# A change to a kernel

A Trainium2 kernel in raw Bass. Each change is traced through the code before it is run; then its result is given, and at the end why.

## The inputs

From the reference program:

~~~python
kernel_name = 'mk_lm_tower_d1_tok_ids2048_r4_6b1248'
_drawn_inputs = setup_inputs
def setup_inputs(seed: int=0):
    np.random.seed(seed)
    _w = jnp.asarray
    def _rec_inputs():
        import jax
        import jax.numpy as jnp
        _rk = jax.random.key(seed)
        x = jax.random.randint(jax.random.fold_in(_rk, 1), (4, 1024), 0, 168, jnp.int32)
        return x
    x = _rec_inputs()
    def _L0_tok_setup():
        import jax, jax.numpy as jnp
        import numpy as np
        NUM_SLOTS = 168
        NUM_CATS = 512
        BATCH, SEQ = (128, 200)
        key = jax.random.key(seed)
        k1, k2 = jax.random.split(key)
        inputs_hour = jax.random.randint(k1, (BATCH, SEQ), 0, NUM_SLOTS)
        catid_time_matrix = jax.random.normal(k2, (NUM_SLOTS, NUM_CATS), dtype=jnp.float32)
        return {'inputs_hour': inputs_hour, 'catid_time_matrix': catid_time_matrix}
    _L0_tok_all = _L0_tok_setup()
    _L0_tok_in = {k: v for k, v in _L0_tok_all.items() if k in ('catid_time_matrix',)}
    del _L0_tok_all
    def _L0_attn_setup():
        import jax, jax.numpy as jnp
        import numpy as np
        import math
        NUM_HEADS = 16
        key = jax.random.key(seed)
        ks = jax.random.split(key, 5)
        B, S, D = (2, 512, 512)
        scale = 1.0 / math.sqrt(D)
        return {'x': jax.random.normal(ks[0], (B, S, D), dtype=jnp.float32), 'Wq': jax.random.normal(ks[1], (D, D), dtype=jnp.float32) * scale, 'Wk': jax.random.normal(ks[2], (D, D), dtype=jnp.float32) * scale, 'Wv': jax.random.normal(ks[3], (D, D), dtype=jnp.float32) * scale, 'Wp': jax.random.normal(ks[4], (D, D), dtype=jnp.float32) * scale}
    _L0_attn_all = _L0_attn_setup()
    _L0_attn_in = {k: v for k, v in _L0_attn_all.items() if k in ('Wq', 'Wk', 'Wv', 'Wp')}
    del _L0_attn_all
    def _L0_ffn_setup():
        import jax, jax.numpy as jnp
        import numpy as np
        B, S, D_IN, D_OUT = (4, 512, 512, 512)
        EPS = 1e-10
        key = jax.random.key(seed)
        kx, kw, kb = jax.random.split(key, 3)
        x = jax.random.normal(kx, (B, S, D_IN), dtype=jnp.float32)
        weight = jax.random.normal(kw, (D_OUT, D_IN), dtype=jnp.float32) * 0.02
        bias = jax.random.normal(kb, (D_OUT,), dtype=jnp.float32) * 0.02
        return {'x': x, 'weight': weight, 'bias': bias}
    _L0_ffn_all = _L0_ffn_setup()
    _L0_ffn_in = {k: v for k, v in _L0_ffn_all.items() if k in ('weight', 'bias')}
    del _L0_ffn_all
    return {'x': x, 'L0_tok_catid_time_matrix': _L0_tok_in['catid_time_matrix'], 'L0_attn_Wq': _L0_attn_in['Wq'], 'L0_attn_Wk': _L0_attn_in['Wk'], 'L0_attn_Wv': _L0_attn_in['Wv'], 'L0_attn_Wp': _L0_attn_in['Wp'], 'L0_ffn_weight': _L0_ffn_in['weight'], 'L0_ffn_bias': _L0_ffn_in['bias']}
def setup_inputs(seed=0):
    import zlib
    import numpy as np
    out = dict(_drawn_inputs(seed))
    spreads = {}
    factors = {}
    for name, (base, spread) in spreads.items():
        noise = np.random.default_rng([zlib.crc32(name.encode()), seed]).standard_normal(out[name].shape)
        drawn = base * np.exp(spread * noise) if base else spread * noise
        out[name] = jnp.asarray(drawn.astype(out[name].dtype))
    for name, factor in factors.items():
        out[name] = (out[name] * factor).astype(out[name].dtype)
    return out
~~~

## The kernel

This version passes the check below. Parts that the changes do not touch are left out, as marked.

~~~python
from contextlib import ExitStack
import concourse.bass as bass
from concourse import mybir
ALU = mybir.AluOpType
ACT = mybir.ActivationFunctionType
AX = mybir.AxisListType
F32 = mybir.dt.float32
F16 = mybir.dt.float16
BF16 = mybir.dt.bfloat16
I32 = mybir.dt.int32
U32 = mybir.dt.uint32
ABSMAX = bass.bass_isa.ReduceOp.absmax
RADD = bass.bass_isa.ReduceOp.add
P = 128
LN_EPS = 1e-5
QUANT_EPS = 1e-10
NEG = -1e30
EXPONENT = 0x7F800000
X_SCALE = 1024.0
def lm_tower_kernel(nc, ids, table, wq_t, wk_t, wv_t, wp_t, wf_t, bias, out, probs_dram):
    B, S = ids.shape
    T, D = table.shape
    H = 16
    HD = D // H
    TB = T - P
    NT = B * S // P
    TPB = S // P
    PAIRS = NT // 2
    KC = D // P
    HG = 3
    NG = -(-H // HG)
    SLOTS = 2 * NG
    UH = 4
    GU = H // UH
# ... lines 35 to 37 left out
    LW, LT, LA = 1, 3, 4
    O_AT = (LA + NG - 1, LA + NG + 1)
    OT_AT = O_AT[1] + 1
    OL_AT = OT_AT + 1
    H_AT = {OL_AT + 1: range(0, 6), OL_AT + 2: range(6, 12)}
    N_AT = OL_AT + 3
    ST_AT = N_AT + 1
    XN_AT = ST_AT + 1
    XT_AT = XN_AT + 1
    XL_AT = XT_AT + 1
    Y_AT = {XL_AT + 1: range(0, 2), XL_AT + 2: range(2, 8)}
    B_AT = XL_AT + 1
    OUT_AT = XL_AT + 3
    BY_DVE = (5,)
    WP_AT, WF_AT = (0, 6), (0, 8)
    MASK_AT = ((1, 0), (1, 2), (2, 0))
    COUNTS_AHEAD = 12
    G_AT = (7, 10, 11, 11)
    PEELED = 3
    INV_SQRT = float(HD) ** -0.5
    ctx = ExitStack()
    with ctx:
        def sb(name, shape, dt):
            return ctx.enter_context(nc.sbuf_tensor(name, shape, dt))
        def sem(name):
            return ctx.enter_context(nc.semaphore(name))
        def pb(name):
            return ctx.enter_context(nc.psum_tensor(name, [P, 512], F32))
        tbl = sb("tbl", [P, 2, D], F32)
        wq = sb("wq", [P, KC, D], F32)
        wk = sb("wk", [P, KC, D], F32)
        wv = sb("wv", [P, KC, D], F32)
        wp = sb("wp", [P, KC, D], F32)
# ... lines 71 to 91 left out
        amax = sb("amax", [P, 4, 2], F32)
# ... lines 93 to 97 left out
        up = sb("up", [P, 4], F32)
# ... lines 99 to 103 left out
        khi = sb("khi", [P, KC, T], F16)
        klo = sb("klo", [P, KC, T], F16)
        kstack = sb("kstack", [P, H, T], F16)
        v_a = sb("v_a", [P, H, V1], F32)
        v_b = sb("v_b", [TB, H, V1], F32)
        v_rest = sb("v_rest", [HG * TB, NG, HG * V1], F32)
        wp_s = wq
        packed = ids_row[:].bitcast(F16).rearrange("p (w c n) -> p w c n", w=4, c=KC)
        wp_hi, wp_lo, wneg, wtern = (packed[:, i] for i in range(4))
        wabs = sb("wabs", [P, 1], F32)
        wsum = sb("wsum", [P, 1], F32)
        thr = sb("thr", [P, 4], F32)
        oh_row = sb("oh_row", [P, 2, B * S], F16)
# ... lines 117 to 121 left out
        NW, NWT = 3, 3
# ... lines 123 to 126 left out
        W = sb("W", [P, NW, HG, T], F32)
        WC = sb("WC", [P, NW, HG * T], F32)
        WT = sb("WT", [P, NWT, 4, P], F32)
# ... lines 130 to 133 left out
        o_hi, o_lo, x_hi, x_lo = (parts[:, i] for i in range(4))
# ... lines 135 to 144 left out
        sc = [pb("sc0"), pb("sc1")]
        ring = [pb("ring0"), pb("ring1")]
        av = [pb("av0"), pb("av1")]
        tl = [pb("tl0"), pb("tl1")]
        s_tbl, s_ids_row, s_ids_col, s_bias = sem("tbl_in"), sem("ids_row_in"), sem("ids_col_in"), sem("bias_in")
        s_wq, s_wk, s_wv, s_wp, s_wf = (sem(f"w{n}_in") for n in "qkvpf")
        s_const, s_zero, s_nmax, s_exp0, s_rsum = (sem(n) for n in ("const_set", "zero_set", "nmax_set", "exp0_done", "rsum_set"))
        s_probs, s_pdram, s_st0, s_var0, s_rstd0, s_lnt = (sem(n) for n in ("probs_set", "probs_stored", "st0_set", "var0_set", "rstd0_set", "lnt_set"))
        s_lntt_ps, s_lntt, s_q_ps, s_k_ps, s_v_ps = (sem(n) for n in ("lntT_psum", "lntT_set", "q_psum", "k_psum", "v_psum"))
        s_amax, s_gmax, s_kmax, s_up, s_downs, s_down = (sem(n) for n in ("amax_set", "gmax_set", "kmax_set", "up_set", "downs_set", "down_set"))
        s_qs, s_qhi, s_qlo = (sem(n) for n in ("qs_set", "qhi_set", "qlo_set"))
        s_ks, s_khi, s_klo, s_kst = (sem(n) for n in ("ks_set", "khi_set", "klo_set", "kstack_in"))
        s_va, s_vb, s_vrest = (sem(n) for n in ("va_set", "vb_set", "vrest_in"))
        s_wps, s_wphi, s_wplo = (sem(n) for n in ("wps_set", "wphi_set", "wplo_set"))
        s_wabs, s_wsum, s_thr, s_wneg, s_wtern = (sem(n) for n in ("wabs_set", "wsum_set", "thr_set", "wneg_set", "wtern_set"))
        s_ohrow, s_ohcol, s_ohsum, s_cnt_ps, s_cnt, s_mask = (sem(n) for n in ("ohrow_set", "ohcol_set", "ohsum_set", "count_psum", "count_set", "mask_set"))
        s_ring_in, s_ring_out = sem("ring_filled"), sem("ring_evacuated")
        s_score, s_nb, s_e = (sem(n) for n in ("scores_ready", "shift_ready", "exp_ready"))
        s_wpool, s_wdve = sem("weighted_by_pool"), sem("weighted_by_dve")
        s_q4 = [sem(f"q4_in{u}") for u in range(GU)]
        s_av, s_now, s_mnow = sem("attended"), sem("count_now_set"), sem("mask_now_set")
        s_rden, s_o, s_ot, s_ohi, s_olo = (sem(n) for n in ("rden_set", "o_ready", "oT_psum", "ohi_ready", "olo_ready"))
        s_h, s_h2, s_st, s_mv, s_vs, s_rstd, s_h2b = (sem(n) for n in ("h_psum", "h2_ready", "stats_ready", "meanvar_ready", "varscaled", "rstd_ready", "h2b_ready"))
        s_xn, s_xt, s_xhi, s_xlo, s_y, s_out = (sem(n) for n in ("xn_ready", "xT_psum", "xhi_ready", "xlo_ready", "y_psum", "out_ready"))
# ... lines 169 to 171 left out
        ids_flat = ids.rearrange("b s -> (b s)")
        def known(p):
            return p.__class__ is int
        def group_behind(p, j, lag):
            back = (j - lag) // SLOTS
            q, jj = p + back, (j - lag) % SLOTS
            if known(p) and not 0 <= q < PAIRS:
                return None
            return q, jj
        def tile_behind(p, j, at):
            if (j - at) % NG:
                return None
            d = (j - at) // NG
            q, s = p + d // 2, d % 2
            if known(p) and not 0 <= q < PAIRS:
                return None
            return q, s
        def gkey(p, j, more=0):
            return p * SLOTS + (j + more)
        def nkey(p, s, more=0):
            return p * 2 + (s + more)
        def wait(eng, s, value):
            if not known(value) or value > 0:
                eng.wait_ge(s, value)
        assert all(G_AT[u] > NG + (UH * u + UH - 1) // HG - 1 for u in range(GU))
        def units_after(j):
            return [u for u in range(GU) if G_AT[u] == j]
        def by_dve(jj):
            return jj % NG in BY_DVE
        DVE_SLOTS = [jj for jj in range(SLOTS) if by_dve(jj)]
        POOL_SLOTS = [jj for jj in range(SLOTS) if not by_dve(jj)]
        def wait_weighted(eng, q, jj):
            if by_dve(jj):
                eng.wait_ge(s_wdve, (q * len(DVE_SLOTS) + (DVE_SLOTS.index(jj) + 1)) * 2)
            else:
                eng.wait_ge(s_wpool, (q * len(POOL_SLOTS) + (POOL_SLOTS.index(jj) + 1)) * 2)
# ... lines 208 to 211 left out
        PER_PAIR = len(uses)
        def ring_index(p, kind, i):
            if known(p) and p < 0:
                return i
            at = uses.index((kind, i))
            if known(p) and p >= PAIRS - 1:
                lost = (GU if p == PAIRS else 0) + sum(k == "g" for k, _ in uses[:at]) * (p == PAIRS - 1)
                return GU - LT + PER_PAIR * p + at - lost
            return p * PER_PAIR + (GU - LT + at)
        def ring_bank(kind, i):
            return (GU - LT + uses.index((kind, i))) % 2
        def ring_of_group(p, j):
            return ring_index(p + (j + LT) // SLOTS, "t", (j + LT) % SLOTS)
        assert PER_PAIR % 2 == 0
        def bank_at(p, kind, i):
            if known(p):
                return ring[ring_index(p, kind, i) % 2]
            return ring[ring_bank(kind, i)]
        def weight(eng, ops, q, jj, c, done):
            n = len(heads[jj % NG])
            eng.wait_ge(s_e, gkey(q, jj, 1))
            if not known(q) or gkey(q, jj) >= NW:
                eng.wait_ge(s_ring_in, ring_of_group(q + (jj - NW) // SLOTS, (jj - NW) % SLOTS) + 1)
            w = W[:, jj % NW, 0:n, :]
            wide = WC[:, jj % NW, 0:n * P].rearrange("p (a t) -> p a t", a=n)
            rest = WC[:, jj % NW, n * P:n * T].rearrange("p (a t) -> p a t", a=n)
            ops.tensor_tensor(wide, w[:, :, 0:P], c[:, :, 0:P].to_broadcast([P, n, P]), ALU.mult).then_inc(done, 1)
            ops.tensor_tensor(rest, w[:, :, P:T], c[:, :, P:T].to_broadcast([P, n, TB]), ALU.mult).then_inc(done, 1)
        block = ctx.enter_context(nc.Block())
        @block.sync
        def _(sp):
            sp.dma_start(tbl[:, 0, :], table[0:P, :]).then_inc(s_tbl, 16)
            sp.dma_start(tbl[0:TB, 1, :], table[P:T, :]).then_inc(s_tbl, 16)
            sp.dma_start(ids_col[:], ids_flat.rearrange("(n p) -> p n", p=P), allow_slow_non_contiguous=True).then_inc(s_ids_col, 16)
            sp.dma_start(wk[:], wk_t.rearrange("(c p) n -> p c n", p=P)).then_inc(s_wk, 16)
            sp.dma_start(ids_row[:], ids_flat.rearrange("(a n) -> a n", a=1).to_broadcast([P, B * S])).then_inc(s_ids_row, 16)
            sp.dma_start(wq[:], wq_t.rearrange("(c p) n -> p c n", p=P)).then_inc(s_wq, 16)
            sp.dma_start(wv[:], wv_t.rearrange("(c p) n -> p c n", p=P)).then_inc(s_wv, 16)
            sp.wait_ge(s_probs, 2)
            sp.dma_start(probs_rows[0:P, :], probs[:, 0, :]).then_inc(s_pdram, 16)
            sp.dma_start(probs_rows[P:T, :], probs[0:TB, 1, :]).then_inc(s_pdram, 16)
            sp.dma_start(wp[:], wp_t.rearrange("(c p) n -> p c n", p=P)).then_inc(s_wp, 16)
            sp.dma_start(wf[:], wf_t.rearrange("(c p) n -> p c n", p=P)).then_inc(s_wf, 16)
            sp.dma_start(bias_b[:], bias.rearrange("(a d) -> a d", a=1).to_broadcast([P, D])).then_inc(s_bias, 16)
            sp.wait_ge(s_khi, 1)
            for r in (0, 1):
                for a in range(4):
                    sp.dma_start(kstack[HD * r:HD * r + HD, a::4, :], khi[HD * a:HD * a + HD, :, :]).then_inc(s_kst, 16)
            sp.wait_ge(s_klo, 1)
            for r in (2, 3):
                for a in range(4):
                    sp.dma_start(kstack[HD * r:HD * r + HD, a::4, :], klo[HD * a:HD * a + HD, :, :]).then_inc(s_kst, 16)
            sp.wait_ge(s_vb, 2)
            sp.wait_ge(s_zero, 2)
            for a in range(HG):
                n = len(range(a, H, HG))
                sp.dma_start(v_rest[TB * a:TB * a + TB, 0:n, V1 * a:V1 * a + V1], v_b[:, a::HG, :]).then_inc(s_vrest, 16)
            def spread(p, u):
                for odd in range(2):
                    for half in range(2):
                        sp.dma_start(q4[64 * half:64 * half + 64, UH * u + odd:UH * u + UH:2, :],
                                     qx[64 * odd:64 * odd + 64, u, :, :]).then_inc(s_q4[u], 16)
            for u in range(GU):
                sp.wait_ge(s_ring_out, u + 1)
                spread(0, u)
            def body(p):
                for j in range(SLOTS):
                    if not known(p) or p < PAIRS - 1:
                        for u in units_after(j):
                            sp.wait_ge(s_ring_out, ring_index(p, "g", u) + 1)
                            spread(p, u)
                    if (t := tile_behind(p, j, OUT_AT)) is not None:
                        q, s = t
                        sp.wait_ge(s_out, nkey(q, s, 1))
                        sp.dma_start(out_rows[bass.ds(q * (2 * P) + s * P, P), :], y[:, s, :]).then_inc(s_store[s], 16)
            for p in range(PEELED):
                body(p)
            with sp.Fori(PEELED, PAIRS - 1) as p:
                body(p)
            body(PAIRS - 1)
            body(PAIRS)
            body(PAIRS + 1)
            for s in range(2):
                sp.wait_ge(s_store[s], 16 * PAIRS)
        @block.gpsimd
        def _(pool):
# ... lines 298 to 302 left out
            nc.gpsimd.memset(ident16[:], 0.0).then_inc(s_const, 1)
            nc.gpsimd.memset(tri[:], 1.0).then_inc(s_const, 1)
            nc.gpsimd.memset(neg_half[:], -0.5).then_inc(s_const, 1)
            pool.wait_ge(s_const, 6)
            nc.gpsimd.affine_select(out=ident[:], in_=ident[:], compare_op=ALU.not_equal, fill=1.0, base=0,
                                    pattern=[[-1, P]], channel_multiplier=1).then_inc(s_const, 1)
            nc.gpsimd.affine_select(out=ident16[:], in_=ident16[:], compare_op=ALU.not_equal, fill=1.0, base=0,
                                    pattern=[[-1, P]], channel_multiplier=1).then_inc(s_const, 1)
            nc.gpsimd.affine_select(out=tri[:], in_=tri[:], compare_op=ALU.is_ge, fill=0.0, base=0,
                                    pattern=[[1, P]], channel_multiplier=-1).then_inc(s_const, 1)
            nc.gpsimd.memset(ones16[:], 1.0).then_inc(s_const, 1)
            nc.gpsimd.memset(amax[:], 0.0).then_inc(s_zero, 1)
            nc.gpsimd.memset(v_rest[:], 0.0).then_inc(s_zero, 1)
            nc.gpsimd.memset(qstack[:, 1], 0.0).then_inc(s_zero, 1)
            pool.wait_ge(s_var0, 2)
            nc.gpsimd.tensor_tensor(rstd0[:, 0:1], var0[:, 0:1], neg_half[:, 0:1], ALU.pow).then_inc(s_rstd0, 1)
            nc.gpsimd.tensor_tensor(rstd0[0:TB, 1:2], var0[0:TB, 1:2], neg_half[0:TB, 0:1], ALU.pow).then_inc(s_rstd0, 1)
            pool.wait_ge(s_ids_col, 16)
            def fetch_ids(q, s):
                nc.gpsimd.tensor_copy(prow_id[:, s:s + 1], ids_col[:, bass.ds(q * 2 + s, 1)]).then_inc(s_pid, 1)
            def fetch(s):
                nc.gpsimd.indirect_dma_start(
                    prow[:, s, :], None, probs_rows[:, :],
                    bass.IndirectOffsetOnAxis(prow_id[:, s:s + 1].bitcast(U32), 0)).then_inc(s_prow[s], 16)
            for s in range(2):
                fetch_ids(0, s)
            pool.wait_ge(s_pdram, 32)
            pool.wait_ge(s_pid, 2)
            for s in range(2):
                fetch(s)
            for i, (w0, w1) in enumerate(((0, 2), (2, 4))):
                pool.wait_ge(s_amax, (4, 7)[i])
                nc.gpsimd.partition_all_reduce(gmax[:, w0:w1, :].rearrange("p a b -> p (a b)"),
                                               amax[:, w0:w1, :].rearrange("p a b -> p (a b)"), P, ABSMAX).then_inc(s_gmax, 1)
            pool.wait_ge(s_wabs, 1)
            nc.gpsimd.partition_all_reduce(wsum[:], wabs[:], P, RADD).then_inc(s_wsum, 1)
            pool.wait_ge(s_cnt, NT)
            pool.wait_ge(s_bias, 16)
            def body(p):
                for j in range(SLOTS):
                    if (t := group_behind(p, j, LW)) is not None and not by_dve(j - LW):
                        q, jj = t
                        if jj % NG == 0:
                            pool.wait_ge(s_now, nkey(q, jj // NG, 1))
                        weight(pool, nc.gpsimd, q, jj, count_now[:, jj // NG:jj // NG + 1, :], s_wpool)
                    if (t := tile_behind(p, j, ST_AT)) is not None:
                        q, s = t
                        pool.wait_ge(s_vs, nkey(q, s, 1))
                        wait(pool, s_xn, nkey(q, s, -1))
                        nc.gpsimd.tensor_tensor(rstd[:, s:s + 1], vs[:, s:s + 1], neg_half[:, 0:1],
                                                ALU.pow).then_inc(s_rstd, 1)
                    if (t := tile_behind(p, j, B_AT)) is not None:
                        q, s = t
                        more = not known(q) or q < PAIRS - 1
                        pool.wait_ge(s_h2, nkey(q, s, 1))
                        if more:
                            fetch_ids(q + 1, s)
                        wait(pool, s_out, nkey(q, s, -1))
                        if more:
                            pool.wait_ge(s_pid, nkey(q, s, 3))
                        nc.gpsimd.tensor_tensor(h2b[:, s, :], h2[:, s, :], bias_b[:], ALU.add).then_inc(s_h2b, 1)
                        if more:
                            fetch(s)
# ... lines 366 to 373 left out
        def _(act):
            for c, n in ((0, P), (1, TB)):
                act.wait_ge(s_nmax, c + 1)
                nc.scalar.activation(probs[0:n, c, :], tbl[0:n, c, :], ACT.Exp, bias=nmax[0:n, c:c + 1],
                                     accum_out=esum[0:n, c:c + 1]).then_inc(s_exp0, 1)
            for half in range(2):
                act.wait_ge(s_lntt_ps, half + 1)
                nc.scalar.copy(lnt_t[:, 2 * half:2 * half + 2, :],
                               tl[half][:, 0:2 * T].rearrange("p (c t) -> p c t", t=T)).then_inc(s_lntt, 1)
            def evacuate_counts(e):
                act.wait_ge(s_cnt_ps, e + 1)
                for b in range(2):
                    nc.scalar.copy(count[:, (2 * (e % 2) + b) * TPB + e // 2, :],
                                   tl[e % 2][:, b * T:b * T + T]).then_inc(s_cnt, 1)
            for e in range(COUNTS_AHEAD):
                evacuate_counts(e)
            act.wait_ge(s_zero, 3)
            for kc, n in ((0, P), (1, TB)):
                act.wait_ge(s_qs, kc + 1)
                src = qs[0:n, kc, :].rearrange("p (h d) -> p h d", h=H)
                nc.scalar.copy(qstack[0:n, kc, :, 0, :], src).then_inc(s_qhi, 1)
            act.wait_ge(s_ks, 2)
            nc.scalar.copy(khi[:], ks[:]).then_inc(s_khi, 1)
            for e in range(COUNTS_AHEAD, 2 * TPB):
                evacuate_counts(e)
            def evacuate_gather(u, bank):
                nc.scalar.copy(qx[:, u, :, :], bank[:].rearrange("p (v i) -> p v i", v=2)).then_inc(s_ring_out, 1)
            for u in range(GU):
                act.wait_ge(s_ring_in, u + 1)
                evacuate_gather(u, ring[u % 2])
            act.wait_ge(s_wf, 16)
            nc.scalar.activation(ids_row[:, 0:KC * D].bitcast(F32), wf[:].rearrange("p c n -> p (c n)"), ACT.Abs,
                                 accum_out=wabs[:]).then_inc(s_wabs, 1)
            def body(p):
                for j in range(SLOTS):
                    if (t := group_behind(p, j, LT)) is not None:
                        q, jj = t
                        act.wait_ge(s_ring_in, ring_index(p, "t", j) + 1)
                        wait(act, s_av, gkey(q, jj, 1 - NWT))
                        used = (HG + 1 if len(heads[jj % NG]) == HG else 2) * P
                        nc.scalar.copy(WT[:, jj % NWT, 0:used // P, :], bank_at(p, "t", j)[:, 0:used].rearrange(
                            "p (a i) -> p a i", i=P)).then_inc(s_ring_out, 1)
                    if not known(p) or p < PAIRS - 1:
                        for u in units_after(j):
                            act.wait_ge(s_ring_in, ring_index(p, "g", u) + 1)
                            act.wait_ge(s_q4[u], p * 64 + 64)
                            evacuate_gather(u, bank_at(p, "g", u))
                    if group_behind(p, j, 0) is not None:
                        n = len(heads[j % NG])
                        act.wait_ge(s_nb, gkey(p, j, 1))
                        if not known(p) or gkey(p, j) >= NW:
                            wait_weighted(act, p + (j - NW) // SLOTS, (j - NW) % SLOTS)
                        for a in range(n):
                            ex = nc.scalar.activation(W[:, j % NW, a, :], sc[j % 2][:, a * T:a * T + T], ACT.Exp,
                                                      bias=nb[:, j % 4, a:a + 1], scale=-1.0)
                        ex.then_inc(s_e, 1)
                    if known(p) and (p, j) == WP_AT:
                        act.wait_ge(s_wps, 1)
                        nc.scalar.copy(wp_hi, wp_s[:]).then_inc(s_wphi, 1)
                    if (t := tile_behind(p, j, OT_AT)) is not None:
                        q, s = t
                        act.wait_ge(s_ot, nkey(q, s, 1))
                        wait(act, s_h, nkey(q, s, -1))
                        nc.scalar.copy(o_hi[:, s], tl[s][:].rearrange("p (c i) -> p c i", c=KC)).then_inc(s_ohi, 1)
                    if (t := tile_behind(p, j, XT_AT)) is not None:
                        q, s = t
                        act.wait_ge(s_xt, nkey(q, s, 1))
                        wait(act, s_y, nkey(q, s, -1))
                        nc.scalar.copy(x_hi[:, s], tl[s][:].rearrange("p (c i) -> p c i", c=KC)).then_inc(s_xhi, 1)
            for p in range(PEELED):
                body(p)
            with act.Fori(PEELED, PAIRS - 1) as p:
                body(p)
            body(PAIRS - 1)
            body(PAIRS)
            body(PAIRS + 1)
        @block.vector
        def _(dve):
            dve.wait_ge(s_tbl, 32)
            for c, n in ((0, P), (1, TB)):
                nc.vector.tensor_reduce(nmax[0:n, c:c + 1], tbl[0:n, c, :], AX.X, ALU.max,
                                        negate=True).then_inc(s_nmax, 1)
            for c, n in ((0, P), (1, TB)):
                dve.wait_ge(s_exp0, c + 1)
                nc.vector.reciprocal(rsum[0:n, c:c + 1], esum[0:n, c:c + 1]).then_inc(s_rsum, 1)
                dve.wait_ge(s_rsum, c + 1)
                nc.vector.tensor_scalar(probs[0:n, c, :], probs[0:n, c, :], rsum[0:n, c:c + 1], None,
                                        ALU.mult).then_inc(s_probs, 1)
            for c, n in ((0, P), (1, TB)):
                dve.wait_ge(s_probs, c + 1)
# ... lines 464 to 470 left out
            def one_hot(b):
                nc.vector.tensor_tensor(
                    oh_col[:, b], ids_col[:, b * TPB:(b + 1) * TPB].unsqueeze(2).to_broadcast([P, TPB, T]),
                    id_free[:].unsqueeze(1).to_broadcast([P, TPB, T]), ALU.is_equal).then_inc(s_ohcol, 1)
            one_hot(0)
            for c, n in ((0, P), (1, TB)):
                dve.wait_ge(s_rstd0, c + 1)
                nc.vector.tensor_scalar(lnt[0:n, c, :], probs[0:n, c, :], mv0[0:n, c, 0:1], rstd0[0:n, c:c + 1],
                                        ALU.subtract, ALU.mult).then_inc(s_lnt, 1)
            for b in range(1, B):
                one_hot(b)
# ... lines 482 to 488 left out
            for c in range(2):
                nc.vector.tensor_scalar(oh_row[:, c, :], ids_row[:], id_part[:, c:c + 1], None,
                                        ALU.is_equal).then_inc(s_ohrow, 1)
            dve.wait_ge(s_zero, 1)
            for c in range(2):
                dve.wait_ge(s_k_ps, c + 1)
                nc.vector.tensor_reduce(amax[:, 1, c:c + 1], av[c][:, 0:2 * T], AX.X, ALU.max,
                                        apply_absolute_value=True).then_inc(s_amax, 1)
            for c, n in ((0, P), (1, TB)):
                dve.wait_ge(s_q_ps, c + 1)
                nc.vector.tensor_reduce(amax[0:n, 0, c:c + 1], sc[c][0:n, :], AX.X, ALU.max,
                                        apply_absolute_value=True).then_inc(s_amax, 1)
            def scale_up(i, w0, w1):
                dve.wait_ge(s_gmax, i + 1)
                nc.vector.tensor_reduce(kmax[:, w0:w1], gmax[:, w0:w1, :], AX.X, ALU.max).then_inc(s_kmax, 1)
                dve.wait_ge(s_kmax, 4 * i + 1)
                nc.vector.tensor_scalar(kmag[:, w0:w1], kmax[:, w0:w1], 1e-18, None, ALU.max).then_inc(s_kmax, 1)
                dve.wait_ge(s_kmax, 4 * i + 2)
                nc.vector.tensor_scalar(power[:, w0:w1].bitcast(U32), kmag[:, w0:w1].bitcast(U32), EXPONENT, None,
                                        ALU.bitwise_and).then_inc(s_kmax, 1)
                nc.vector.tensor_scalar(upinv[:, w0:w1].bitcast(U32), kmag[:, w0:w1].bitcast(U32), EXPONENT, EXPONENT,
                                        ALU.bitwise_and, ALU.bitwise_xor).then_inc(s_kmax, 1)
                dve.wait_ge(s_kmax, 4 * i + 4)
                nc.vector.tensor_scalar(up[:, w0:w1], upinv[:, w0:w1], 4096.0, None, ALU.mult).then_inc(s_up, 1)
            scale_up(0, 0, 2)
            nc.vector.tensor_tensor(downs[:, 0:1], power[:, 0:1], power[:, 1:2], ALU.mult).then_inc(s_downs, 1)
            dve.wait_ge(s_downs, 1)
            nc.vector.tensor_scalar(down[:, 0:1], downs[:, 0:1], -2.0 ** -26, INV_SQRT, ALU.mult, ALU.mult).then_inc(s_down, 1)
            dve.wait_ge(s_up, 1)
            for kc, n in ((0, P), (1, TB)):
                nc.vector.tensor_scalar(qs[0:n, kc, :], sc[kc][0:n, :], up[0:n, 0:1], None, ALU.mult).then_inc(s_qs, 1)
            for c in range(2):
                nc.vector.tensor_scalar(ks[:, 2 * c:2 * c + 2, :].rearrange("p c t -> p (c t)"), av[c][:, 0:2 * T],
                                        up[:, 1:2], None, ALU.mult).then_inc(s_ks, 1)
            for kc, n in ((0, P), (1, TB)):
                dve.wait_ge(s_qs, kc + 1)
                dve.wait_ge(s_qhi, kc + 1)
                nc.vector.tensor_tensor(qstack[0:n, kc, :, 1, :], qs[0:n, kc, :].rearrange("p (h d) -> p h d", h=H),
                                        qstack[0:n, kc, :, 0, :], ALU.subtract).then_inc(s_qlo, 1)
            dve.wait_ge(s_khi, 1)
            dve.wait_ge(s_ks, 2)
            nc.vector.tensor_tensor(klo[:], ks[:], khi[:], ALU.subtract).then_inc(s_klo, 1)
            dve.wait_ge(s_wp, 16)
            nc.vector.tensor_reduce(amax[:, 3, 0:1], wp[:].rearrange("p c n -> p (c n)"), AX.X, ALU.max,
                                    apply_absolute_value=True).then_inc(s_amax, 1)
            for c, n in ((0, P), (1, TB)):
                dve.wait_ge(s_v_ps, c + 1)
                nc.vector.tensor_reduce(amax[0:n, 2, c:c + 1], ring[c][0:n, :], AX.X, ALU.max,
                                        apply_absolute_value=True).then_inc(s_amax, 1)
            scale_up(1, 2, 4)
            dve.wait_ge(s_up, 2)
            nc.vector.tensor_scalar(v_b[:, :, 0:HD], ring[1][0:TB, :].rearrange("p (h d) -> p h d", h=H), up[0:TB, 2:3],
                                    None, ALU.mult).then_inc(s_vb, 1)
            nc.vector.memset(v_b[:, :, HD:V1], 1.0).then_inc(s_vb, 1)
            nc.vector.tensor_scalar(v_a[:, :, 0:HD], ring[0][:].rearrange("p (h d) -> p h d", h=H), up[:, 2:3],
                                    None, ALU.mult).then_inc(s_va, 1)
            nc.vector.memset(v_a[:, :, HD:V1], 1.0).then_inc(s_va, 1)
            dve.wait_ge(s_cnt, NT)
            def make_mask(b):
                h = slice(b * TPB, (b + 1) * TPB)
                nc.vector.tensor_scalar(mask[:, h, :], count[:, h, :], 0.0, NEG, ALU.is_equal, ALU.mult).then_inc(s_mask, 1)
            make_mask(0)
            def prepare_wp():
                nc.vector.tensor_tensor(downs[:, 1:2], power[:, 2:3], power[:, 3:4], ALU.mult).then_inc(s_downs, 1)
                dve.wait_ge(s_downs, 2)
                nc.vector.tensor_scalar(down[:, 1:2], downs[:, 1:2], 2.0 ** -26, None, ALU.mult).then_inc(s_down, 1)
                nc.vector.tensor_scalar(wp_s[:], wp[:], up[:, 3:4], None, ALU.mult).then_inc(s_wps, 1)
                dve.wait_ge(s_wphi, 1)
                dve.wait_ge(s_wps, 1)
                nc.vector.tensor_tensor(wp_lo, wp_s[:], wp_hi, ALU.subtract).then_inc(s_wplo, 1)
            def prepare_wf():
                dve.wait_ge(s_wsum, 1)
                nc.vector.tensor_scalar(thr[:, 0:1], wsum[:], 1.0 / (D * D), None, ALU.mult).then_inc(s_thr, 1)
                dve.wait_ge(s_thr, 1)
                nc.vector.tensor_scalar(thr[:, 1:2], thr[:, 0:1], QUANT_EPS, 0.5, ALU.add, ALU.mult).then_inc(s_thr, 1)
                nc.vector.tensor_scalar(thr[:, 3:4], thr[:, 0:1], 1.0 / X_SCALE, None, ALU.mult).then_inc(s_thr, 1)
                dve.wait_ge(s_thr, 3)
                nc.vector.tensor_scalar(thr[:, 2:3], thr[:, 1:2], -1.0, None, ALU.mult).then_inc(s_thr, 1)
                dve.wait_ge(s_thr, 4)
                nc.vector.tensor_scalar(wneg, wf[:], thr[:, 2:3], None, ALU.is_lt).then_inc(s_wneg, 1)
                dve.wait_ge(s_wneg, 1)
                nc.vector.scalar_tensor_tensor(out=wtern.rearrange("p c n -> p (c n)"),
                                               in0=wf[:].rearrange("p c n -> p (c n)"), scalar=thr[:, 1:2],
                                               in1=wneg.rearrange("p c n -> p (c n)"), op0=ALU.is_gt,
                                               op1=ALU.subtract).then_inc(s_wtern, 1)
            dve.wait_ge(s_down, 1)
            scores_out = dve.alloc_register("scores_out")
            def copy_mask(q, s):
                nc.vector.tensor_copy(mask_now[:, s % 2:s % 2 + 1, :],
                                      mask[:, bass.ds(q * 2 + s, 1), :]).then_inc(s_mnow, 1)
# ... lines 579 to 682 left out
        def _(pe):
# ... lines 684 to 693 left out
            def counts(n):
                for _ in range(n):
# ... lines 696 to 701 left out
                    if e == 0:
                        pe.wait_ge(s_lntt, 2)
                    wait(pe, s_cnt, 2 * (e - 1))
                    bank = tl[e % 2][:, 0:2 * T].rearrange("p (b t) -> p b t", b=2)
                    mm = nc.tensor.matmul(bank, tri[:], oh_col[:, 2 * b2:2 * b2 + 2, c, :], start=True, stop=(c == 0))
# ... lines 707 to 714 left out
                    mm = nc.tensor.matmul(av[g // 2][:, (g % 2) * T:(g % 2) * T + T], wk[:, c, g * P:g * P + P],
                                          lnt_t[:, c, :], start=(c == 0), stop=(c == KC - 1), skip_group_check=True)
                if g % 2:
                    mm.then_inc(s_k_ps, 1)
            for w, loaded, banks, made in ((wq, s_wq, sc, s_q_ps), (wv, s_wv, ring, s_v_ps)):
                pe.wait_ge(loaded, 16)
                for kc, (t0, n) in enumerate(((0, P), (P, TB))):
                    for c in range(KC):
                        mm = nc.tensor.matmul(banks[kc][0:n, :], lnt_t[:, c, t0:t0 + n], w[:, c, :],
                                              start=(c == 0), stop=(c == KC - 1))
                        if c == KC - 1:
                            mm.then_inc(made, 1)
                        counts(1)
            def gather(pair, u, bank):
                for v in range(UH // 2):
                    for kc in range(2):
                        rhs = oh_row[:, kc, bass.ds(pair * (2 * P), 2 * P)]
                        mm = nc.tensor.matmul(bank[:, v * 2 * P:(v + 1) * 2 * P],
                                              qstack[:, kc, UH * u + 2 * v:UH * u + 2 * v + 2, :, :].rearrange(
                                                  "p h r d -> p (h r d)"), rhs, start=(kc == 0), stop=(kc == 1))
                mm.then_inc(s_ring_in, 1)
            pe.wait_ge(s_ohrow, 2)
            pe.wait_ge(s_qlo, 2)
            pe.wait_ge(s_qhi, 2)
            pe.wait_ge(s_zero, 3)
            pe.wait_ge(s_va, 2)
            for u in range(GU):
                wait(pe, s_ring_out, u - 1)
                gather(0, u, ring[u % 2])
            pe.wait_ge(s_ks, 2)
            pe.wait_ge(s_kst, 16 * 16)
            pe.wait_ge(s_vrest, 16 * HG)
            def scores(p, j):
                s, g = j // NG, j % NG
                n = len(heads[g])
                for u in sorted({heads[g][0] // UH, heads[g][-1] // UH}):
                    pe.wait_ge(s_q4[u], p * 64 + 64)
                wait(pe, s_e, gkey(p, j, -1))
                for a, h in enumerate(heads[g]):
                    mm = nc.tensor.matmul(sc[j % 2][:, a * T:a * T + T], q4[:, h, s * P:s * P + P], kstack[:, h, :],
                                          start=True, stop=True, skip_group_check=True)
                mm.then_inc(s_score, 1)
            def transposes(p, j):
                q, jj = group_behind(p, j, LT)
                n = len(heads[jj % NG])
                e = ring_index(p, "t", j)
                pe.wait_ge(s_ring_out, e - 1)
                wait_weighted(pe, q, jj)
                bank, w = bank_at(p, "t", j), WC[:, jj % NW, :]
                for a in range(n):
                    nc.tensor.transpose(bank[:, a * P:a * P + P], w[:, a * P:a * P + P], ident[:])
                nc.tensor.transpose(bank[0:n * TB, n * P:n * P + P], w[:, n * P:n * T], ident[:]).then_inc(s_ring_in, 1)
            def attend(q, jj):
                s, g = jj // NG, jj % NG
                n = len(heads[g])
                pe.wait_ge(s_ring_out, ring_of_group(q, jj) + 1)
                b = 0 if heads[g][0] < HB0 else 1
                if heads[g][0] in (0, HB0):
                    wait(pe, s_o, nkey(q, s) * 2 + (b - 1))
                first = heads[g][0] in (0, HB0)
                for a, h in enumerate(heads[g]):
                    at = V1 * (h - HB0 * b)
                    nc.tensor.matmul(av[b][:, at:at + V1], WT[:, jj % NWT, a, :], v_a[:, h, :],
                                     start=(first and a == 0), stop=False, skip_group_check=True)
                at = V1 * (heads[g][0] - HB0 * b)
                nc.tensor.matmul(av[b][:, at:at + n * V1], WT[0:n * TB, jj % NWT, n, :], v_rest[0:n * TB, g, 0:n * V1],
                                 start=False, stop=(g in (NG // 2 - 1, NG - 1)), skip_group_check=True).then_inc(s_av, 1)
            def turn(src, s):
                for c in range(KC):
                    mm = nc.tensor.transpose(tl[s][:, c * P:c * P + P], src[:, s, c * P:c * P + P], ident[:])
                return mm
            wp_passes = [(c, a, b) for c in range(KC) for a, b in ((o_hi, wp_hi), (o_hi, wp_lo), (o_lo, wp_hi))]
            wf_passes = [(c, a, wtern) for a in (x_hi, x_lo) for c in range(KC)]
            def project(s, passes, which):
                for i in which:
                    c, a, b = passes[i]
                    mm = nc.tensor.matmul(tl[s][:], a[:, s, c, :], b[:, c, :], start=(i == 0), stop=(i == len(passes) - 1))
                return mm
            def body(p):
                for j in range(SLOTS):
                    if group_behind(p, j, 0) is not None:
                        scores(p, j)
                    if group_behind(p, j, LT) is not None:
                        transposes(p, j)
                    if (t := group_behind(p, j, LA)) is not None:
                        attend(*t)
                    if not known(p) or p < PAIRS - 1:
                        for u in units_after(j):
                            pe.wait_ge(s_ring_out, ring_index(p, "g", u) - 1)
                            gather(p + 1, u, bank_at(p, "g", u))
                    if (t := tile_behind(p, j, OT_AT)) is not None:
                        q, s = t
                        pe.wait_ge(s_o, nkey(q, s) * 2 + 2)
                        wait(pe, s_out, nkey(q, s, -1))
                        turn(o32, s).then_inc(s_ot, 1)
                    for at, which in H_AT.items():
                        if (t := tile_behind(p, j, at)) is not None:
                            q, s = t
                            if which[0] == 0:
                                pe.wait_ge(s_olo, nkey(q, s, 1))
                                if known(q) and q == 0:
                                    pe.wait_ge(s_wplo, 1)
                            mm = project(s, wp_passes, which)
                            if which[-1] == len(wp_passes) - 1:
                                mm.then_inc(s_h, 1)
                    if (t := tile_behind(p, j, XT_AT)) is not None:
                        q, s = t
                        pe.wait_ge(s_xn, nkey(q, s, 1))
                        turn(xn, s).then_inc(s_xt, 1)
                    for at, which in Y_AT.items():
                        if (t := tile_behind(p, j, at)) is not None:
                            q, s = t
                            if which[0] == 0:
                                pe.wait_ge(s_xlo, nkey(q, s, 1))
                                if known(q) and q == 0:
                                    pe.wait_ge(s_wtern, 1)
                            mm = project(s, wf_passes, which)
                            if which[-1] == len(wf_passes) - 1:
                                mm.then_inc(s_y, 1)
# ... lines 834 to 840 left out
def kernel(x, L0_tok_catid_time_matrix, L0_attn_Wq, L0_attn_Wk, L0_attn_Wv, L0_attn_Wp, L0_ffn_weight, L0_ffn_bias):
# ... lines 842 to 855 left out
    args = [nc.dram_tensor(n, a.shape, mybir.dt.from_np(a.dtype), kind="ExternalInput").ap() for n, a in arrays.items()]
    shape = (*arrays["ids"].shape, arrays["table"].shape[1])
    out = nc.dram_tensor("out", shape, F32, kind="ExternalOutput").ap()
    scratch = nc.dram_tensor("probs_by_id", arrays["table"].shape, F32, kind="Internal").ap()
# ... lines 860 to 863 left out
~~~

## The check

Each version is built for the chip and then run in the instruction-level simulator with its race detector on. The run must end, and the outputs must be finite and agree with the reference within bounds. A version can fail by a data race, a semaphore race, a deadlock, NaN or inf, wrong values, a read of memory that it has not written, or a refusal by the build. The simulator fills memory that was never written with NaN and refuses most reads of bytes that still belong to an earlier tile. The race detector takes semaphore waits and drains, with what follows from them, as order. Queue order serves between TensorE's matmuls and transposes, except in the row-tile case below; on another engine it does not order a compute instruction's write after an earlier compute instruction's read, whatever the distance. It also counts as data races, when nothing orders them, two engines on one PSUM bank and 32-partition quadrant, reads included; two matmuls from different row tiles of one tiling mode into one bank and quadrant; and two Pool instructions in which different Q7 cores both read or both write the same 16 partitions, the cores being counted from each operand's start partition. A wait on an engine's compute instruction covers its earlier compute instructions. Most reads of SBUF or PSUM bytes last written under another tensor's name are refused, padding included.

## Change 1, to the kernel above

~~~diff
--- before.py
+++ after.py
@@ -51,6 +51,7 @@
     BY_DVE = (5,)
     WP_AT, WF_AT = (0, 6), (0, 8)
     MASK_AT = ((1, 0), (1, 2), (2, 0))
+    KLO_BY_POOL = [(2, 2), (2, 3), (3, 0), (3, 1), (3, 2), (3, 3)]
     COUNTS_AHEAD = 12
     G_AT = (7, 10, 11, 11)
     PEELED = 3
@@ -107,7 +108,6 @@
         v_a = sb("v_a", [P, H, V1], F32)
         v_b = sb("v_b", [TB, H, V1], F32)
         v_rest = sb("v_rest", [HG * TB, NG, HG * V1], F32)
-        wp_s = wq
         packed = ids_row[:].bitcast(F16).rearrange("p (w c n) -> p w c n", w=4, c=KC)
         wp_hi, wp_lo, wneg, wtern = (packed[:, i] for i in range(4))
         wabs = sb("wabs", [P, 1], F32)
@@ -153,9 +153,9 @@
         s_lntt_ps, s_lntt, s_q_ps, s_k_ps, s_v_ps = (sem(n) for n in ("lntT_psum", "lntT_set", "q_psum", "k_psum", "v_psum"))
         s_amax, s_gmax, s_kmax, s_up, s_downs, s_down = (sem(n) for n in ("amax_set", "gmax_set", "kmax_set", "up_set", "downs_set", "down_set"))
         s_qs, s_qhi, s_qlo = (sem(n) for n in ("qs_set", "qhi_set", "qlo_set"))
-        s_ks, s_khi, s_klo, s_kst = (sem(n) for n in ("ks_set", "khi_set", "klo_set", "kstack_in"))
+        s_ks, s_khi, s_klo, s_kst, s_kst_pool = (sem(n) for n in ("ks_set", "khi_set", "klo_set", "kstack_in", "kstack_in_by_pool"))
         s_va, s_vb, s_vrest = (sem(n) for n in ("va_set", "vb_set", "vrest_in"))
-        s_wps, s_wphi, s_wplo = (sem(n) for n in ("wps_set", "wphi_set", "wplo_set"))
+        s_wphi, s_wplo = (sem(n) for n in ("wphi_set", "wplo_set"))
         s_wabs, s_wsum, s_thr, s_wneg, s_wtern = (sem(n) for n in ("wabs_set", "wsum_set", "thr_set", "wneg_set", "wtern_set"))
         s_ohrow, s_ohcol, s_ohsum, s_cnt_ps, s_cnt, s_mask = (sem(n) for n in ("ohrow_set", "ohcol_set", "ohsum_set", "count_psum", "count_set", "mask_set"))
         s_ring_in, s_ring_out = sem("ring_filled"), sem("ring_evacuated")
@@ -260,7 +260,8 @@
             sp.wait_ge(s_klo, 1)
             for r in (2, 3):
                 for a in range(4):
-                    sp.dma_start(kstack[HD * r:HD * r + HD, a::4, :], klo[HD * a:HD * a + HD, :, :]).then_inc(s_kst, 16)
+                    if (r, a) not in KLO_BY_POOL:
+                        sp.dma_start(kstack[HD * r:HD * r + HD, a::4, :], klo[HD * a:HD * a + HD, :, :]).then_inc(s_kst, 16)
             sp.wait_ge(s_vb, 2)
             sp.wait_ge(s_zero, 2)
             for a in range(HG):
@@ -330,10 +331,17 @@
             pool.wait_ge(s_pid, 2)
             for s in range(2):
                 fetch(s)
-            for i, (w0, w1) in enumerate(((0, 2), (2, 4))):
-                pool.wait_ge(s_amax, (4, 7)[i])
+            def reduce_amax(w0, w1):
                 nc.gpsimd.partition_all_reduce(gmax[:, w0:w1, :].rearrange("p a b -> p (a b)"),
                                                amax[:, w0:w1, :].rearrange("p a b -> p (a b)"), P, ABSMAX).then_inc(s_gmax, 1)
+            pool.wait_ge(s_amax, 5)
+            reduce_amax(0, 2)
+            pool.wait_ge(s_klo, 1)
+            for i, (r, a) in enumerate(KLO_BY_POOL):
+                if i == len(KLO_BY_POOL) // 2:
+                    pool.wait_ge(s_amax, 7)
+                    reduce_amax(2, 4)
+                nc.gpsimd.dma_start(kstack[HD * r:HD * r + HD, a::4, :], klo[HD * a:HD * a + HD, :, :]).then_inc(s_kst_pool, 16)
             pool.wait_ge(s_wabs, 1)
             nc.gpsimd.partition_all_reduce(wsum[:], wabs[:], P, RADD).then_inc(s_wsum, 1)
             pool.wait_ge(s_cnt, NT)
@@ -400,10 +408,14 @@
                 nc.scalar.copy(qx[:, u, :, :], bank[:].rearrange("p (v i) -> p v i", v=2)).then_inc(s_ring_out, 1)
             for u in range(GU):
                 act.wait_ge(s_ring_in, u + 1)
-                evacuate_gather(u, ring[u % 2])
+                evacuate_gather(u, sc[u % 2])
             act.wait_ge(s_wf, 16)
+            act.wait_ge(s_ohrow, 2)
             nc.scalar.activation(ids_row[:, 0:KC * D].bitcast(F32), wf[:].rearrange("p c n -> p (c n)"), ACT.Abs,
                                  accum_out=wabs[:]).then_inc(s_wabs, 1)
+            act.wait_ge(s_up, 2)
+            act.wait_ge(s_wabs, 1)
+            nc.scalar.activation(wp_hi, wp[:], ACT.Copy, scale=up[:, 3:4]).then_inc(s_wphi, 1)
             def body(p):
                 for j in range(SLOTS):
                     if (t := group_behind(p, j, LT)) is not None:
@@ -427,19 +439,6 @@
                             ex = nc.scalar.activation(W[:, j % NW, a, :], sc[j % 2][:, a * T:a * T + T], ACT.Exp,
                                                       bias=nb[:, j % 4, a:a + 1], scale=-1.0)
                         ex.then_inc(s_e, 1)
-                    if known(p) and (p, j) == WP_AT:
-                        act.wait_ge(s_wps, 1)
-                        nc.scalar.copy(wp_hi, wp_s[:]).then_inc(s_wphi, 1)
-                    if (t := tile_behind(p, j, OT_AT)) is not None:
-                        q, s = t
-                        act.wait_ge(s_ot, nkey(q, s, 1))
-                        wait(act, s_h, nkey(q, s, -1))
-                        nc.scalar.copy(o_hi[:, s], tl[s][:].rearrange("p (c i) -> p c i", c=KC)).then_inc(s_ohi, 1)
-                    if (t := tile_behind(p, j, XT_AT)) is not None:
-                        q, s = t
-                        act.wait_ge(s_xt, nkey(q, s, 1))
-                        wait(act, s_y, nkey(q, s, -1))
-                        nc.scalar.copy(x_hi[:, s], tl[s][:].rearrange("p (c i) -> p c i", c=KC)).then_inc(s_xhi, 1)
             for p in range(PEELED):
                 body(p)
             with act.Fori(PEELED, PAIRS - 1) as p:
@@ -494,6 +493,9 @@
                 dve.wait_ge(s_k_ps, c + 1)
                 nc.vector.tensor_reduce(amax[:, 1, c:c + 1], av[c][:, 0:2 * T], AX.X, ALU.max,
                                         apply_absolute_value=True).then_inc(s_amax, 1)
+            dve.wait_ge(s_wp, 16)
+            nc.vector.tensor_reduce(amax[:, 3, 0:1], wp[:].rearrange("p c n -> p (c n)"), AX.X, ALU.max,
+                                    apply_absolute_value=True).then_inc(s_amax, 1)
             for c, n in ((0, P), (1, TB)):
                 dve.wait_ge(s_q_ps, c + 1)
                 nc.vector.tensor_reduce(amax[0:n, 0, c:c + 1], sc[c][0:n, :], AX.X, ALU.max,
@@ -528,9 +530,6 @@
             dve.wait_ge(s_khi, 1)
             dve.wait_ge(s_ks, 2)
             nc.vector.tensor_tensor(klo[:], ks[:], khi[:], ALU.subtract).then_inc(s_klo, 1)
-            dve.wait_ge(s_wp, 16)
-            nc.vector.tensor_reduce(amax[:, 3, 0:1], wp[:].rearrange("p c n -> p (c n)"), AX.X, ALU.max,
-                                    apply_absolute_value=True).then_inc(s_amax, 1)
             for c, n in ((0, P), (1, TB)):
                 dve.wait_ge(s_v_ps, c + 1)
                 nc.vector.tensor_reduce(amax[0:n, 2, c:c + 1], ring[c][0:n, :], AX.X, ALU.max,
@@ -552,10 +551,11 @@
                 nc.vector.tensor_tensor(downs[:, 1:2], power[:, 2:3], power[:, 3:4], ALU.mult).then_inc(s_downs, 1)
                 dve.wait_ge(s_downs, 2)
                 nc.vector.tensor_scalar(down[:, 1:2], downs[:, 1:2], 2.0 ** -26, None, ALU.mult).then_inc(s_down, 1)
-                nc.vector.tensor_scalar(wp_s[:], wp[:], up[:, 3:4], None, ALU.mult).then_inc(s_wps, 1)
                 dve.wait_ge(s_wphi, 1)
-                dve.wait_ge(s_wps, 1)
-                nc.vector.tensor_tensor(wp_lo, wp_s[:], wp_hi, ALU.subtract).then_inc(s_wplo, 1)
+                nc.vector.scalar_tensor_tensor(out=wp_lo.rearrange("p c n -> p (c n)"),
+                                               in0=wp[:].rearrange("p c n -> p (c n)"), scalar=up[:, 3:4],
+                                               in1=wp_hi.rearrange("p c n -> p (c n)"), op0=ALU.mult,
+                                               op1=ALU.subtract).then_inc(s_wplo, 1)
             def prepare_wf():
                 dve.wait_ge(s_wsum, 1)
                 nc.vector.tensor_scalar(thr[:, 0:1], wsum[:], 1.0 / (D * D), None, ALU.mult).then_inc(s_thr, 1)
@@ -737,13 +737,12 @@
             pe.wait_ge(s_qlo, 2)
             pe.wait_ge(s_qhi, 2)
             pe.wait_ge(s_zero, 3)
-            pe.wait_ge(s_va, 2)
             for u in range(GU):
                 wait(pe, s_ring_out, u - 1)
-                gather(0, u, ring[u % 2])
+                gather(0, u, sc[u % 2])
             pe.wait_ge(s_ks, 2)
-            pe.wait_ge(s_kst, 16 * 16)
-            pe.wait_ge(s_vrest, 16 * HG)
+            pe.wait_ge(s_kst, 16 * (16 - len(KLO_BY_POOL)))
+            pe.wait_ge(s_kst_pool, 16 * len(KLO_BY_POOL))
             def scores(p, j):
                 s, g = j // NG, j % NG
                 n = len(heads[g])
@@ -759,6 +758,8 @@
                 n = len(heads[jj % NG])
                 e = ring_index(p, "t", j)
                 pe.wait_ge(s_ring_out, e - 1)
+                if known(p) and gkey(q, jj) == 0:
+                    pe.wait_ge(s_va, 2)
                 wait_weighted(pe, q, jj)
                 bank, w = bank_at(p, "t", j), WC[:, jj % NW, :]
                 for a in range(n):
@@ -769,6 +770,9 @@
                 n = len(heads[g])
                 pe.wait_ge(s_ring_out, ring_of_group(q, jj) + 1)
                 b = 0 if heads[g][0] < HB0 else 1
+                if known(q) and gkey(q, jj) == 0:
+                    pe.wait_ge(s_va, 2)
+                    pe.wait_ge(s_vrest, 16 * HG)
                 if heads[g][0] in (0, HB0):
                     wait(pe, s_o, nkey(q, s) * 2 + (b - 1))
                 first = heads[g][0] in (0, HB0)
~~~

### Trace

1. The hunks, in order:
- `KLO_BY_POOL` is a new list of six (r, a) pairs.
- The alias `wp_s = wq` goes.
- `s_kst_pool` is added and `s_wps` dropped.
- SP skips the six listed `kstack` copies.
- Pool issues those six from its own queue. Its first absmax now waits `s_amax` 5, the second 7, and the second sits among the DMAs.
- ACT evacuates the first four gathers from `sc[u % 2]`. It adds waits on `s_ohrow`, `s_up` and `s_wabs`, and writes `wp_hi` straight from `wp`.
- ACT's body loses the `WP_AT` block, the `o_hi` copy (`s_ohi`) and the `x_hi` copy (`s_xhi`).
- DVE moves the `wp` absmax ahead of the q ones and builds `wp_lo` with one `scalar_tensor_tensor`.
- PE gathers into `sc`, splits the `kstack` wait in two, and moves the `s_va` and `s_vrest` waits into `transposes` and `attend`.

2. Do the split `kstack` copies cover everything? Rows r = 2, 3 give eight (r, a) pairs. SP keeps (2,0) and (2,1), plus the eight from khi, which is ten. PE waits `16 * (16 - len(KLO_BY_POOL))` = 160 on `s_kst` and 96 on `s_kst_pool`. The destinations are disjoint partition and head sets. Pool waits `s_klo` 1 before the first copy, so `klo` is written. The counts close.

3. Can the `s_amax` thresholds be met by the wrong increments? DVE increments for k twice, wp once, q twice, making 5, and then `scale_up(0, 0, 2)` waits `s_gmax` 1. The v reductions bring 7. All increments come from one engine in program order, so 5 covers columns 0 and 1, and 7 covers columns 2 and 3.
Does Pool's wait on `s_klo` before the second absmax make a cycle? `klo` needs `s_khi`, from ACT after `s_ks`, which needs only the first absmax. The v reductions follow `klo` and need `s_v_ps` from PE, whose printed waits there do not involve Pool's second reduction. No cycle shows here.

4. Is `wp_hi` written over live bytes? It lies in `ids_row`, beneath the `wabs` scratch `ids_row[:, 0:KC * D].bitcast(F32)`. The one-hot rows read `ids_row`, and ACT waits `s_ohrow` 2 before the scratch write. `s_wabs` 1 then orders the `wp_hi` write after that scratch. `up[:, 3:4]` is covered by `s_up` 2, and `wp` was loaded before the `wp` absmax that feeds it. `wp_lo` waits `s_wphi`, and both its tensor inputs start at partition 0. This closes.

5. Are the q scores in `sc` finished before the gathers overwrite them? DVE reads `sc[kc]` for amax and then for `qs`. PE waits `s_qlo` 2, later on DVE than both reads. The entry to the gathers closes.

6. Are the gathers finished being read before the score matmuls overwrite `sc`? The prologue runs `wait(pe, s_ring_out, u - 1)` and `gather(0, u, sc[u % 2])`. By hand:
- u = 0 writes sc0, with no wait.
- u = 1 writes sc1, with no wait.
- u = 2 writes sc0 after `s_ring_out` 1.
- u = 3 writes sc1 after `s_ring_out` 2.
After the loop, PE therefore knows only that ACT has read units 0 and 1. ACT's reads of unit 2 from sc0 and unit 3 from sc1 are still open. In the old code they used `ring`, and the first transposes into each bank guarded that.

7. Does something before `scores(0, 0)` close it? The waits are `s_ks` 2 (DVE, before the gathers), `s_kst` 160 (SP copies issued before any `spread`) and `s_kst_pool` 96 (Pool, after `s_klo`, `s_amax` 7 and earlier waits). None follows ACT's unit 2 copy. Removing the prologue's `s_va` and `s_vrest` waits loses no cover either, since those come from DVE and SP work that does not wait for unit 2.
Inside `scores(0, 0)`, three-head groups put heads 0 to 2 in unit 0, so the wait is `s_q4[0]` 64. That DMA set follows `s_ring_out` 1 only. `wait(pe, s_e, gkey(p, j, -1))` has value -1 and emits nothing.

8. So the first score matmul into `sc[0]` is unordered with ACT's `evacuate_gather(2, sc[0])`, which reads the whole bank. At j = 1 the wait covers units 0 and 1, and sc1 is open against unit 3 likewise. The first wait that covers unit 2 is in `transposes` at j = 3, on `s_ring_out`. The Trainium skill's PSUM page states that a TensorE write and a ScalarE access to one bank and quadrant must be kept apart by a semaphore and that the hardware does not arbitrate. Long `kstack` DMAs may make the copy finish first in time, but no wait says so. This is a finding.

9. Does moving `s_va` leave `ring` open? The first write of `ring` after the v projection is now the first transposes at p = 0, j = 3, which wait `s_va` 2. This comes after `s_vb` on DVE, so both v banks are read. `attend` waits `s_vrest` before its first read of `v_rest`. This closes.

10. Who now writes `o_hi` and `x_hi`? The only printed writers, with `s_ohi` and `s_xhi`, are deleted from ACT, and no hunk adds others. PE's `project` reads `o_hi` after `s_olo`. The DVE lines that make `o_lo` are left out. In the passing code, PE did not wait on `s_ohi` itself before its read of ACT's `o_hi`; DVE presumably waited on `s_ohi`. With no increment, that wait would never end. If no such wait exists, PE reads `o_hi` unwritten. Either way the first tile's tail cannot complete correctly. This is met at OT_AT and later, well after the first scores.

11. Weighing. Two faults stand. The missing `o_hi` and `x_hi` copies point to a hang late in the first pair, partly through unseen lines. The unguarded reuse of `sc[0]` rests on printed waits alone, holds under any schedule for a detector that takes only waits and drains, with what follows from them, as order between two engines, and is met at j = 0. The forecast is a data race between PE's first scores and ACT's copy of gather unit 2, with a hang as the next candidate.

Verdict before the run: it fails with a data race (chance of passing: 2 in 100).

### Result

The version failed with a data race.

~~~text
PsumBankConflict: PSUM bank conflict (core 0): PE WRITE(sc0) and the earlier Activation READ(sc0) both use PSUM bank 0, partitions 0-31, and nothing orders them: the earlier instruction is Activation instruction #42 and engine PE is only synchronized with Activation instructions through #41.
Prior Instruction I-754 : ACT TensorCopy wait:S[ring_filled]>=3 out=[dt.float16@qx_set+1024:[[2048, 128], [1, 512]]] in=[dt.float32@sc0_set:[[512, 128], [1, 512]]]  update:S[ring_evacuated]++1
Current Instruction I-2439 :  PE Matmult wait:S[q4_in0]>=64 out=[dt.float32@sc0_set:[[512, 128], [1, 168]]] in=[dt.float16@kstack_set:[[2688, 128], [1, 168]], dt.float16@q4_set:[[4096, 128], [1, 128]]] start_tensor_calc=True stop_tensor_calc=True tile_size=(128, 128) tile_position=(0, 0) 
Prior Instruction Traceback:
  File 
~~~

## Why change 1 failed

Another version passed the same check. Against the failing version (the hunks that bear on the fault; 4 others are left out):

~~~diff
--- before.py
+++ after.py
@@ -740,6 +752,7 @@
             for u in range(GU):
                 wait(pe, s_ring_out, u - 1)
                 gather(0, u, sc[u % 2])
+            pe.wait_ge(s_ring_out, GU)
             pe.wait_ge(s_ks, 2)
             pe.wait_ge(s_kst, 16 * (16 - len(KLO_BY_POOL)))
             pe.wait_ge(s_kst_pool, 16 * len(KLO_BY_POOL))
~~~

Change 1 moves the first four gathers from `ring[u % 2]` into `sc[u % 2]`. In the loop, `wait(pe, s_ring_out, u - 1)` makes PE wait for at most `s_ring_out` 2, so PE knows only that ACT has copied units 0 and 1. Unit 2 may still be being read out of sc0. Next come `s_ks`, `s_kst`, `s_kst_pool` and, in `scores(0, 0)`, `s_q4[0]` at 64. SP issues that unit-0 spread after `s_ring_out` 1. None follows ACT's unit-2 copy, I-754, which waits `ring_filled` 3. The first score matmul, I-2439, writes sc0, and the message says PE is synchronized with Activation only through #41, the copy being #42.

In the earlier kernel the units sat in `ring`, so the scores touched other banks.

The repair's `pe.wait_ge(s_ring_out, GU)` requires all four copies before any score, which orders both sc0 and sc1: a cure. The restored `o_hi` and `x_hi` copies and the `s_ring_zero` memset, in the hunks left out, are separate matters.

The rule is in the message and on the PSUM page: a TensorE write and a ScalarE read of one bank and quadrant must be separated by a semaphore, since the hardware does not arbitrate. A chip is exposed whenever the accesses overlap; how often was not run.

The trace in hindsight. Steps 6 to 8 decided it, naming the same bank, unit 2 and the `s_q4[0]` wait of 64; the unit 3 case on sc1 is not run. Step 7 called the `gkey(p, j, -1)` wait value -1 and emitting nothing, which holds. Step 8 is false in one place: the first wait that covers unit 2 is not in `transposes` at j = 3 but in `scores(0, 2)`, where `s_q4[2]` at 64 follows SP's wait for `s_ring_out` 3. That is still after the first writes of sc0 and sc1, so the finding stands. Step 11 places the hang late in the first pair, but `OT_AT` is 12, equal to `SLOTS`, so the first tile's tail runs in `body(1)`. Step 10 partly rests on left-out DVE lines: the hang is not run, but the missing `o_hi` and `x_hi` copies are plain, and the passing version restores both. Step 9 says the `ring` reuse closes and did not ask about unwritten `ring[1]` partitions (the v matmul writes 40 of them and the last transpose of a three-head group 120, while ACT copies 128), which the passing version now zeroes; no run shows whether that was needed. Step 3's cycle check covered printed waits only.

To carry over. When a staging loop moves onto banks that another stage writes next, count how many evacuations the loop's lagging wait leaves open on exit, and find the wait covering them before the first new write.
